# A change to a kernel

A Trainium2 kernel in raw Bass for eight cores. Each change is traced through the code before it is run; then its result is given, and at the end why.

## The inputs

From the reference program:

~~~python
kernel_name = 'mk_recurrent_d1_jaxref_1024_29ab9c'
~~~

The reference program's inputs, by name, type and shape, before any split over the cores:

~~~text
L0_attn_x: float32 [8, 2048, 1024]
L0_attn_win_f: float32 [4096, 1024]
L0_attn_wconv_f: float32 [2048, 1, 4]
L0_attn_bconv_f: float32 [2048]
L0_attn_wx_f: float32 [96, 2048]
L0_attn_wdt_f: float32 [2048, 64]
L0_attn_bdt_f: float32 [2048]
L0_attn_Alog_f: float32 [2048, 16]
L0_attn_Dp_f: float32 [2048]
L0_attn_wout_f: float32 [1024, 2048]
L0_attn_win_b: float32 [4096, 1024]
L0_attn_wconv_b: float32 [2048, 1, 4]
L0_attn_bconv_b: float32 [2048]
L0_attn_wx_b: float32 [96, 2048]
L0_attn_wdt_b: float32 [2048, 64]
L0_attn_bdt_b: float32 [2048]
L0_attn_Alog_b: float32 [2048, 16]
L0_attn_Dp_b: float32 [2048]
L0_attn_wout_b: float32 [1024, 2048]
L0_attn_wproj: float32 [1024, 2048]
L0_attn_bproj: float32 [1024]
L0_ffn_W1: float32 [4096, 1024]
L0_ffn_b1: float32 [4096]
L0_ffn_W2: float32 [1024, 4096]
L0_ffn_b2: float32 [1024]
~~~

## The kernel

This version passes the check below. Parts that the changes do not touch are left out, as marked.

~~~python
import math
import numpy as np
import ml_dtypes
from contextlib import ExitStack
import concourse.bass as bass
import concourse.mybir as mybir
from concourse.bass_utils import run_bass_kernel_spmd
F32 = mybir.dt.float32
BF16 = mybir.dt.bfloat16
AF = mybir.ActivationFunctionType
ALU = mybir.AluOpType
AX = mybir.AxisListType.X
P = 128
T, D, E, NS, RK, FF = 2048, 1024, 2048, 16, 64, 4096
TC = 512
NCH = T // TC
NET = E // P
NKD = D // P
NFT = FF // P
GN = 4
NG = NS // GN
NSTEP = 2 * NCH * NET
LEAD = 19
UR = 20
EPSQ = 1e-5
MAGIC = 12582912.0
SPCAP = 25.0
NQ = 56
FARAWAY = 1e36
ENGS = ("sync", "gpsimd", "vector", "scalar", "tensor")
class Sem:
    def __init__(self, nc, ctx, name):
        self.h = ctx.enter_context(nc.semaphore(name))
        self.name = name
        self.n = 0
class Bld:
    def __init__(self, nc):
        self.nc = nc
        self.st = {e: [] for e in ENGS}
        self.seen = {e: {} for e in ENGS}
    def wait(self, eng, *toks):
        for tok in toks:
            if tok is None:
                continue
            sem, v = tok
            if self.seen[eng].get(sem.name, 0) >= v:
                continue
            self.seen[eng][sem.name] = v
            self.st[eng].append(lambda e, h=sem.h, vv=v: e.wait_ge(h, vv))
    def op(self, eng, fn, sem=None):
        if sem is None:
            self.st[eng].append(fn)
            return None
        sem.n += 1
        self.st[eng].append(lambda e, f=fn, h=sem.h: f(e).then_inc(h, 1))
        return (sem, sem.n)
    def dma(self, eng, sem, out, in_):
        sem.n += 16
        self.st[eng].append(lambda e, o=out, i=in_, h=sem.h:
                            e.dma_start(out=o, in_=i).then_inc(h, 16))
        return (sem, sem.n)
    def flush(self):
        with self.nc.Block() as blk:
            for eng in ENGS:
                def runner(e, fns=tuple(self.st[eng])):
                    for f in fns:
                        f(e)
                getattr(blk, eng)(runner)
def build_program():
    nc = bass.Bass("TRN2", target_bir_lowering=False)
    dr = {}
    def din(name, shape):
        dr[name] = nc.dram_tensor(name, list(shape), F32, kind="ExternalInput").ap()
# ... lines 74 to 87 left out
    y_out = nc.dram_tensor("y", [T, D], F32, kind="ExternalOutput").ap()
    def scr(name, shape):
        return nc.dram_tensor(name, list(shape), BF16, kind="Internal").ap()
# ... lines 91 to 98 left out
    with ExitStack() as ctx:
        def sb(name, cols, dt=BF16, rows=P):
            return ctx.enter_context(nc.sbuf_tensor(name, [rows, cols], dt))
        def sems(name, k):
            return [Sem(nc, ctx, f"{name}{i}") for i in range(k)]
        sPE, sV, sA, sP = (Sem(nc, ctx, n) for n in ("sPE", "sV", "sA", "sP"))
# ... lines 105 to 137 left out
        uraw = sb("uraw", 2 * TC)
# ... lines 139 to 172 left out
        ps = ctx.enter_context(nc.psum_tensor("ps", [P, 8 * TC], F32))
        def bank(i):
            return ps[:, i * TC:(i + 1) * TC]
        YB, MU, MC, MB = 4, 5, 6, 7
# ... lines 177 to 183 left out
        def info(s):
            j, et = divmod(s, NET)
            fwd = j < NCH
            return j, et, fwd, (j if fwd else 2 * NCH - 1 - j), (0 if fwd else 1)
        def xn_sl(k, t0, tl):
            return xn[:, k * T + t0:k * T + t0 + tl]
# ... lines 190 to 204 left out
        def xst(i):
            if i % 10 < 6:
                return big[:, (i % 10) * 2048:(i % 10 + 1) * 2048].bitcast(F32)
            return slab[:, (i % 10 - 6) * 2048:(i % 10 - 5) * 2048].bitcast(F32)
        def xnt(i):
            o = 12288 + (i % 2) * D
            return big[:, o:o + D]
        t_x = {}
        def ln_load(i):
            if i >= 10:
                b.wait("sync", norm_v[i - 10])
            t_x[i] = b.dma("sync", sX[i % 10], xst(i), dr["x"][i * P:(i + 1) * P, :])
# ... lines 217 to 247 left out
        def ln_norm(i):
            c, q = divmod(i, 4)
            b.wait("vector", ln_tok[c], xnt_pe.get(i - 2))
            norm_v[i] = b.op("vector", lambda e, o=xnt(i), s=xst(i),
                             r=lnst[:, 96 + i:97 + i], m=lnst[:, 112 + i:113 + i]:
                             e.tensor_scalar(out=o, in0=s, scalar1=r, scalar2=m,
                                             op0=ALU.mult, op1=ALU.add), sV)
        def ln_turn(i, bk):
# ... lines 256 to 264 left out
            emptied[bk] = b.op("scalar", lambda e, i=i, pb=pb: e.activation(
                out=xn[:].rearrange("p (k t) -> p k t", k=NKD)[:, :, i * P:(i + 1) * P],
                in_=pb.rearrange("p (k t) -> p k t", k=NKD), func=AF.Copy), sA)
            if i % 4 == 3:
                xn_rdy[i // 4] = emptied[bk]
        def ln_chunk(c, banks=(0, 1, 2)):
            ln_stats(c)
            for i in range(4 * c, 4 * c + 4):
                ln_norm(i)
                ln_turn(i, banks[i % len(banks)])
        t_diag, diag_v = {}, {}
        def diag_sl(i):
            return hb[:, (i % 12) * 640:(i % 12 + 1) * 640]
        def diag_build(i):
            dst = diag_sl(i)
            b.wait("vector", t_cst, t_id, t_diag.get(i - 12),
                   conv_pe[i - 12] if 12 <= i < NET + 12 else None)
            diag_v[i] = b.op("vector", lambda e, i=i, o=dst: e.tensor_mul(
                out=o.rearrange("p (k t) -> p k t", k=5),
                in0=ident[:].unsqueeze(1).broadcast_to([P, 5, P]),
                in1=cw[:, i * 5:(i + 1) * 5].unsqueeze(2).broadcast_to([P, 5, P])), sV)
            b.wait("sync", diag_v[i])
            t_diag[i] = b.dma("sync", sDgS[i % 12], diagq[i], dst)
# ... lines 288 to 296 left out
        def win_sl(i):
            if i < 10:
                return Bsl[:, i * D:(i + 1) * D]
            if i < NET:
                return Csl[:, (i - 10) * D:(i - 9) * D]
            return win[:, (i % 3) * D:(i % 3 + 1) * D]
        def win_load(i):
# ... lines 304 to 308 left out
            sl = win_sl(i)
            src = dr["win_sl_" + "fb"[half]][xt]
            if i < NET:
                w_ld[i] = b.dma("gpsimd", sW0[i], sl, src)
                return
            prev = i - 3 if i - 3 >= NET else None
            assert prev is None or prev in w_back or prev not in w_cast
            if (j == 0 and kind == "z") or (j == 1 and kind == "u"):
                def cast():
                    b.wait("gpsimd", w_pe.get(prev), w_back.get(prev))
                    w_cast.add(i)
                    w_ld[i] = b.dma("gpsimd", sWinG[i % 3], sl, src)
                    later.append((gnow[0] + 1, lambda: win_store(i, half, xt)))
                if prev is None:
                    cast()
                else:
# ... lines 325 to 331 left out
        def win_store(i, half, xt):
            b.wait("sync", w_ld[i])
            w_back[i] = b.dma("sync", sWb[i % 3], winq[half, xt], win_sl(i))
            w_dram[(half, xt)] = w_back[i]
        def win_cast(m):
            def rows(x):
                return x[4 * m:4 * m + 4].rearrange("k p d -> (k p d)") \
                    .rearrange("(r c) -> r c", c=4 * D)
            tok = b.dma("gpsimd", sCast[m], rows(winq[1]), rows(dr["win_sl_b"]))
            for xt in range(4 * m, 4 * m + 4):
                w_dram[(1, xt)] = tok
        def proj_mm(kind, idx, bk):
            i = wpos[(kind, idx)]
            j, et, fwd, c, half = info(idx)
            b.wait("tensor", w_ld[i], xn_rdy[c], emptied.get(bk))
            for k in range(NKD):
                tok = b.op("tensor", lambda e, o=bank(bk),
                           w=win_sl(i)[:, k * P:(k + 1) * P],
                           r=xn_sl(k, c * TC, TC), st=(k == 0), sp=(k == NKD - 1):
                           e.matmul(out=o, lhsT=w, rhs=r, start=st, stop=sp),
                           sPE if k == NKD - 1 else None)
            w_pe[i] = tok
            if i >= NET:
                win_load(i + 3)
            return tok
        u_pe, u_ev, conv_pe, u_rdy = {}, {}, {}, {}
        t_dc, dskip_pe, du_t = {}, {}, {}
        def diagc_load(a):
            if NET <= a < NSTEP:
                j, et, fwd, c, half = info(a)
                b.wait("sync", t_diag[half * NET + et], conv_pe.get(a - 2))
                t_dc[a] = b.dma("sync", sDc[a % 2], diagc[:, (a % 2) * 512:(a % 2 + 1) * 512],
                                diagq[half * NET + et][:, 0:512])
        def u_mm(a, bk=MU):
            u_pe[a] = (proj_mm("u", a, bk), bk)
        def tail_sl(j, et):
            o = ((j % 2) * NET + et) * 4
            return utail[:, o:o + 3]
        def u_evac(a, eng="scalar"):
            j, et, fwd, c, half = info(a)
            tok, bk = u_pe[a]
            sem = sA if eng == "scalar" else sV
            def copy(e, o, i):
                if eng == "vector":
                    return e.tensor_copy(out=o, in_=i)
                return e.activation(out=o, in_=i, func=AF.Copy)
            b.wait(eng, tok, conv_pe.get(a - 2))
            tok = b.op(eng, lambda e, o=uraw[:, (a % 2) * TC:(a % 2 + 1) * TC],
                       i=bank(bk): copy(e, o, i), sem)
            if j % NCH != NCH - 1:
                src = bank(bk)[:, TC - 3:TC] if fwd else bank(bk)[:, 0:3]
                tok = b.op(eng, lambda e, o=tail_sl(j, et), i=src: copy(e, o, i), sem)
            u_ev[a] = emptied[bk] = tok
        def conv_mm(a, bk=MC):
            j, et, fwd, c, half = info(a)
            b.wait("tensor", u_ev[a], t_dc[a] if a >= NET else diag_v[a], emptied.get(bk))
            dgs = diagc[:, (a % 2) * 512:(a % 2 + 1) * 512] if a >= NET else diag_sl(a)
            ur = uraw[:, (a % 2) * TC:(a % 2 + 1) * TC]
            halo = j % NCH != 0
            for sft in range(4):
                dg = dgs[:, (3 - sft) * P:(4 - sft) * P]
                if fwd:
                    o, i = bank(bk)[:, sft:TC], ur[:, 0:TC - sft]
                else:
                    o, i = bank(bk)[:, 0:TC - sft], ur[:, sft:TC]
                last = sft == 3 and not halo
                tok = b.op("tensor", lambda e, o=o, i=i, w=dg, st=(sft == 0), sp=last:
                           e.matmul(out=o, lhsT=w, rhs=i, start=st, stop=sp),
                           sPE if last else None)
                if halo and sft > 0:
                    tl = tail_sl(j - 1, et)
                    if fwd:
                        o, i = bank(bk)[:, 0:sft], tl[:, 3 - sft:3]
                    else:
                        o, i = bank(bk)[:, TC - sft:TC], tl[:, 0:sft]
                    last = sft == 3
                    tok = b.op("tensor", lambda e, o=o, i=i, w=dg, sp=last:
                               e.matmul(out=o, lhsT=w, rhs=i, start=False, stop=sp),
                               sPE if last else None)
            conv_pe[a] = tok
            diagc_load(a + 2)
            return bk
        def u_sl(a):
            return uring[:, (a % UR) * TC:(a % UR + 1) * TC]
        def u_silu(a, bk=MC):
            j, et, fwd, c, half = info(a)
            b.wait("scalar", conv_pe[a], dskip_pe.get(a - UR), du_t.get(a - UR), t_cst)
            u_rdy[a] = emptied[bk] = b.op("scalar", lambda e, o=u_sl(a), i=bank(bk),
                bc=cb[:, half * 32 + et:half * 32 + et + 1]:
                e.activation(out=o, in_=i, func=AF.Silu, bias=bc), sA)
        z_pe, z_rdy, gate_v = {}, {}, {}
        def z_mm(s, bk=MU):
            z_pe[s] = proj_mm("z", s, bk)
        def z_silu(s, bk=MU):
            b.wait("scalar", z_pe[s], gate_v.get(s - 2))
            z_rdy[s] = emptied[bk] = b.op("scalar", lambda e,
                o=zb[:, (s % 2) * TC:(s % 2 + 1) * TC], i=bank(bk):
                e.activation(out=o, in_=i, func=AF.Silu), sA)
        dbc_ev, bcs, t_B, t_C = {}, {}, {}, {}
        dbu_t, cmul_v = {}, {}
# ... lines 432 to 434 left out
        def wx_load(half):
            b.wait("gpsimd", wx_pe[0])
            return b.dma("gpsimd", sWx, wx[:].rearrange("p (k m) -> p k m", k=NET),
                         dr["wx_sl_" + "fb"[half]].transpose([1, 0, 2]))
        def wdt_load(half, tok=None):
            b.wait("gpsimd", tok)
            return b.dma("gpsimd", sWdt, wdt[:], dr["wdt_" + "fb"[half]])
# ... lines 442 to 452 left out
        def bc_load_C(j, g):
            q = j * NG + g
            if q >= 5:
                b.wait("sync", cmul_v[((q - 5) // NG * NET + NET - 1) * NG + (q - 5) % NG])
            b.wait("sync", bcs[j])
            t_C[q] = b.dma("sync", sC[q % 5], Csl[:, (q % 5) * 2048:(q % 5 + 1) * 2048],
                           bc_scr[2 * (j % 2) + 1:2 * (j % 2) + 2, g * 2048:(g + 1) * 2048]
                           .unsqueeze(1).broadcast_to([1, P, 2048]))
        def dbc_mm(j, bk):
            half = 0 if j < NCH else 1
            b.wait("tensor", u_rdy[j * NET + NET - 1], t_wx[half], emptied.get(bk))
            for et in range(NET):
                tok = b.op("tensor", lambda e, o=bank(bk)[0:96, :],
                           w=wx[:, et * 96:(et + 1) * 96], r=u_sl(j * NET + et),
                           st=(et == 0), sp=(et == NET - 1):
                           e.matmul(out=o, lhsT=w, rhs=r, start=st, stop=sp),
                           sPE if et == NET - 1 else None)
            wx_pe[0] = tok
            return tok
        def dbc_evac(j, bk):
            par = j % 2
            b.wait("scalar", wx_pe[0], dl_pe.get((j - 1) * NET - 1), bcs.get(j - 2))
            dbc_ev[j] = emptied[bk] = b.op("scalar", lambda e,
                o=dbc[0:96, par * TC:(par + 1) * TC], i=bank(bk)[0:96, :]:
                e.activation(out=o, in_=i, func=AF.Copy), sA)
            bT_turn(j)
            if j >= 2:
                for g in range(NG):
                    b.wait("sync", t_B.get((j - 2) * NG + g), t_C[(j - 2) * NG + g])
            b.dma("sync", sBcS[par], bc_scr[2 * par:2 * par + 1, :],
                  dbc[RK:RK + NS, par * TC:(par + 1) * TC])
            bcs[j] = b.dma("sync", sBcS[par], bc_scr[2 * par + 1:2 * par + 2, :],
                           dbc[RK + NS:RK + 2 * NS, par * TC:(par + 1) * TC])
            bc_load_C(j, 0)
        t_diagB, diagB_n = {}, {}
        def diagB_sl(j):
            q = j * NG
            return Bsl[:, (q % 5) * 2048:(q % 5 + 1) * 2048]
        def turn(sem, out, in_, k):
            sem.n += 16
            b.st["sync"].append(lambda e, o=out.rearrange("p (k r) -> p k r", k=k), i=in_,
                                h=sem.h: e.dma_start_transpose(out=o, in_=i).then_inc(h, 16))
            return (sem, sem.n)
        def bT_turn(j):
            b.wait("sync", dbc_ev[j], t_bT.get(j - 1), t_diagB.get(j - 1))
            t_bTh[j] = turn(sBT, bTh[:], dbc[RK:RK + NS, (j % 2) * TC:(j % 2 + 1) * TC], 4)
        def bT_copy(j):
            b.wait("scalar", t_bTh[j], t_diagB.get(j - 1))
            t_bT[j] = b.op("scalar", lambda e: e.activation(out=bT[:], in_=bTh[:],
                                                            func=AF.Copy), sA)
            diagB_n[j] = 0
        t_bT, t_bTh = {}, {}
        def diagB_build(j, k):
            q = j * NG
            b.wait("scalar", t_bT[j], t_id,
                   dbu_t[((q - 5) // NG * NET + NET - 1) * NG + NG - 1] if q >= 5 else w_pe[1])
            for i in range(diagB_n[j], diagB_n[j] + k):
                pr, r = divmod(i, 8)
                tb, n = r // 2, 2 * pr + r % 2
                t_diagB[j] = b.op("scalar", lambda e, i=i, tb=tb, n=n: e.activation(
                    out=diagB_sl(j)[:, i * P:(i + 1) * P], in_=ident[:], func=AF.Identity,
                    scale=bT[:, NS * tb + n:NS * tb + n + 1]), sA)
            diagB_n[j] += k
        def dl_sl(s):
            return delta[:, (s % 3) * TC:(s % 3 + 1) * TC]
        def du_sl(s):
            return du[:, (s % 2) * TC:(s % 2 + 1) * TC]
        def dl_bank(s):
            return MC if s <= NSTEP - LEAD + 2 else MU
        def delta_mm(s):
            j, et, fwd, c, half = info(s)
            bk = dl_bank(s)
            b.wait("tensor", dbc_ev[j], t_wdt[half], emptied.get(bk))
            dl_pe[s] = b.op("tensor", lambda e, o=bank(bk), w=wdt[:, et * P:(et + 1) * P],
                            r=dbc[0:RK, (j % 2) * TC:(j % 2 + 1) * TC]:
                            e.matmul(out=o, lhsT=w, rhs=r, start=True, stop=True), sPE)
        def delta_exp(s, late=False):
            j, et, fwd, c, half = info(s)
            bk = dl_bank(s)
            b.wait("scalar", dl_pe[s], dl_rdy.get(s - 1), t_cst, t_cb2)
            if late:
                sp_e[s] = emptied[bk] = b.op("scalar", lambda e, i=bank(bk),
                    bc=cb[:, half * 32 + NET + et:half * 32 + NET + et + 1]:
                    e.activation(out=spe[:], in_=i, func=AF.Exp, bias=bc), sA)
                return
            tok = b.op("scalar", lambda e, i=bank(bk),
                       bc=cb2[:, half * NET + et:half * NET + et + 1]:
                       e.activation(out=i, in_=i, func=AF.Relu, scale=-1.0, bias=bc), sA)
            b.wait("scalar", tok)
            sp_e[s] = emptied[bk] = b.op("scalar", lambda e, i=bank(bk):
                e.activation(out=spe[:], in_=i, func=AF.Exp, scale=-1.0, bias=cst[:, 3:4]), sA)
        def delta_min(s):
            b.wait("vector", sp_e[s])
            sp_e[s] = b.op("vector", lambda e: e.tensor_scalar(
                out=spe[:], in0=spe[:], scalar1=math.exp(SPCAP), scalar2=None, op0=ALU.min), sV)
        def delta_ln(s):
            b.wait("scalar", sp_e[s], du_t.get(s - 3))
            if carried(s):
                t0 = first(s)
                dt_rdy[s] = b.op("scalar", lambda e, o=dt0[:, s % 3:s % 3 + 1]: e.activation(
                    out=o, in_=spe[:, t0:t0 + 1], func=AF.Ln, bias=1.0), sA)
            dl_rdy[s] = b.op("scalar", lambda e, o=dl_sl(s): e.activation(
                out=o, in_=spe[:], func=AF.Ln, bias=1.0), sA)
        def du_mul(s):
            b.wait("vector", dl_rdy[s], u_rdy[s], dbu_t.get((s - 2) * NG + NG - 1),
                   duT_t.get(s - 2))
            du_t[s] = b.op("vector", lambda e, o=du_sl(s), a1=dl_sl(s), a2=u_sl(s):
                           e.tensor_mul(out=o, in0=a1, in1=a2), sV)
        def delta_far(s):
            t0 = first(s)
            b.wait("gpsimd", du_t[s])
            far_t[s] = b.op("gpsimd", lambda e, o=dl_sl(s)[:, t0:t0 + 1]: e.memset(o, FARAWAY), sP)
        far_t, duT_t = {}, {}
        def duT_turn(s):
            b.wait("sync", du_t[s], e_pe.get((s - 1, 1)))
            duT_t[s] = turn(sDuT, duT[:], du_sl(s), 4)
        e_pe = {}
        def e_mm(s, p_):
            j, et, fwd, c, half = info(s)
            pi = 2 * s * NG + p_
            o = (pi % 2) * 1024
            cr = carried(s)
            b.wait("tensor", duT_t[s], t_diagB[j], scan_v.get(pi - 2),
                   emptied.get(2 * (pi % 2)) if pi < 2 else None,
                   emptied.get(2 * (pi % 2) + 1) if pi < 2 else None,
                   fixc_t[s] if cr else None)
            for k in range(4):
                for n in range(2):
                    tok = b.op("tensor", lambda e, k=k, n=n: e.matmul(
                        out=ps[:, o + n * TC + k * P:o + n * TC + (k + 1) * P],
                        lhsT=duT[:, k * P:(k + 1) * P],
                        rhs=diagB_sl(j)[:, (8 * p_ + 2 * k + n) * P:(8 * p_ + 2 * k + n + 1) * P],
                        start=(k == 0), stop=(k == 3 and not cr)),
                        sPE if k == 3 and n == 1 and not cr else None)
            if cr:
                for n in range(2):
                    t0 = o + n * TC + first(s)
                    tok = b.op("tensor", lambda e, n=n, t0=t0: e.matmul(
                        out=ps[:, t0:t0 + 1], lhsT=ident[:],
                        rhs=acar_sl(s)[:, 2 * p_ + n:2 * p_ + n + 1], start=False, stop=True),
                        sPE if n == 1 else None)
            e_pe[(s, p_)] = tok
        yacc_pe, scan_v, hcar_a, exp_a = {}, {}, {}, {}
        t_dd, t_Y = {}, {}
        def hb_sl(G):
            return hb[:, (G % 4) * 2048:(G % 4 + 1) * 2048]
# ... lines 599 to 613 left out
        def ce_half(s, h_):
            G = s * NG
            q = s // NET * NG
            b.wait("gpsimd", scan_v[2 * G + h_], hcar_a.get(G), t_C[q])
            cmul_v[G] = b.op("gpsimd", lambda e, o=hb_sl(G)[:, h_ * 1024:(h_ + 1) * 1024],
                             i=Csl[:, (q % 5) * 2048 + h_ * 1024:(q % 5) * 2048 + (h_ + 1) * 1024]:
                             e.tensor_mul(out=o, in0=o, in1=i), sP)
        def first(s):
            return 0 if info(s)[2] else TC - 1
        def exp_dA(G, n):
            s, g = divmod(G, NG)
            j, et, fwd, c, half = info(s)
            i = G * GN + n
            pi = 2 * G + n // 2
            bk = 2 * (pi % 2) + n % 2
            col = half * 256 + et * NS + g * GN + n
            if g == 0:
                b.wait("scalar", dl_rdy[s], far_t[s], yacc_pe.get(G - 4))
                dst = hb_sl(G)[:, n * TC:(n + 1) * TC]
            else:
                b.wait("scalar", dl_rdy[s], far_t[s], scan_v[pi - 2])
                dst = bank(bk)
            exp_a[i] = b.op("scalar", lambda e, o=dst, d=dl_sl(s), a=A_sb[:, col:col + 1]:
                            e.activation(out=o, in_=d, func=AF.Exp, scale=a), sA)
        def acx_sl(s):
            return acx[:, s % 2 * NS:s % 2 * NS + NS]
        def acar_sl(s):
            return acar[:, s % 2 * NS:s % 2 * NS + NS]
        def carried(s):
            return s < NSTEP and info(s)[0] % NCH != 0
        def fix_b(s):
            j, et, fwd, c, half = info(s)
            col = half * 256 + et * NS
            b.wait("scalar", dt_rdy[s], fixc_t.get(s - 2), t_A)
            fixb_t[s] = b.op("scalar", lambda e, o=acx_sl(s), a=A_sb[:, col:col + NS],
                             d=dt0[:, s % 3:s % 3 + 1]: e.activation(
                                 out=o, in_=a, func=AF.Exp, scale=d), sA)
        def fix_c(s):
            j, et, fwd, c, half = info(s)
            b.wait("gpsimd", fixb_t[s], fix_t.get((s - 2, NG - 1, 1)), e_pe.get((s - 2, 1)),
                   *[hcar_a[(s - NET) * NG + g] for g in range(NG)])
            fixc_t[s] = b.op("gpsimd", lambda e, o=acar_sl(s), i=acx_sl(s),
                             h=hcar[:, et * NS:(et + 1) * NS]:
                             e.tensor_mul(out=o, in0=i, in1=h), sP)
# ... lines 658 to 667 left out
        def scan(G, p_):
            s, g = divmod(G, NG)
            fwd = info(s)[2]
            pi = 2 * G + p_
            b.wait("vector", exp_a[2 * pi + 1])
            h = hb_sl(G)[:, p_ * 1024:(p_ + 1) * 1024]
            a = ps[:, (pi % 2) * 1024:(pi % 2 + 1) * 1024]
            if not fwd:
                h, a = h[:, ::-1], a[:, ::-1]
            d0, d1 = a, h
            if g == 0:
                b.wait("vector", e_pe[(s, p_)])
                d0, d1 = h, a
            else:
                b.wait("vector", dbu_h[pi], fix_t[(s, g, p_)] if carried(s) else None)
            scan_v[pi] = b.op("vector", lambda e: e.tensor_tensor_scan(
                out=h, data0=d0, data1=d1, initial=0.0, op0=ALU.mult, op1=ALU.add), sV)
        def h_carry(G):
            s, g = divmod(G, NG)
            j, et, fwd, c, half = info(s)
            if j % NCH == NCH - 1:
                return
            o = TC - 1 if fwd else 0
            dst = hcar[:, et * NS + g * GN:et * NS + (g + 1) * GN]
            src = hb_sl(G)[:, o:o + (GN - 1) * TC + 1:TC]
            if g == NG - 1 or g == NG - 2 and s < NQ:
                b.wait("vector", scan_v[2 * G + 1])
                hcar_a[G] = b.op("vector", lambda e: e.tensor_copy(out=dst, in_=src), sV)
            else:
                b.wait("scalar", scan_v[2 * G + 1])
                hcar_a[G] = b.op("scalar", lambda e: e.activation(out=dst, in_=src,
                                 func=AF.Copy), sA)
        def c_mul(G):
            s, g = divmod(G, NG)
            q = s // NET * NG + g
            b.wait("vector", scan_v[2 * G + 1], hcar_a.get(G), t_C[q])
            cmul_v[G] = b.op("vector", lambda e, o=hb_sl(G),
                             i=Csl[:, (q % 5) * 2048:(q % 5 + 1) * 2048]:
                             e.tensor_mul(out=o, in0=o, in1=i), sV)
        def diagd_load(s):
            if s < NSTEP:
                j, et, fwd, c, half = info(s)
                b.wait("sync", t_diag[half * NET + et], dskip_pe.get(s - 2))
                t_dd[s] = b.dma("sync", sDd[s % 2], diagd[:, (s % 2) * P:(s % 2 + 1) * P],
                                diagq[half * NET + et][:, 512:640])
        def y_acc(G):
            s, g = divmod(G, NG)
            if g == 0:
                b.wait("tensor", t_dd[s], u_rdy[s], gate_v.get(s - 1))
                dskip_pe[s] = b.op("tensor", lambda e, s=s: e.matmul(
                    out=bank(YB), lhsT=diagd[:, (s % 2) * P:(s % 2 + 1) * P],
                    rhs=u_sl(s), start=True, stop=False), sPE)
                diagd_load(s + 2)
            b.wait("tensor", cmul_v[G])
            for n in range(GN):
                tok = b.op("tensor", lambda e, r=hb_sl(G)[:, n * TC:(n + 1) * TC],
                           sp=(g == NG - 1 and n == GN - 1):
                           e.matmul(out=bank(YB), lhsT=ident[:], rhs=r, start=False,
                                    stop=sp), sPE if n == GN - 1 else None)
            yacc_pe[G] = tok
        def gate(s):
            j, et, fwd, c, half = info(s)
            b.wait("vector", yacc_pe[s * NG + NG - 1], z_rdy[s], t_Y.get(s - 2))
            ysl = yb[:, (s % 2) * TC:(s % 2 + 1) * TC]
            gate_v[s] = b.op("vector", lambda e, o=ysl, z=zb[:, (s % 2) * TC:(s % 2 + 1) * TC]:
                             e.tensor_mul(out=o, in0=bank(YB), in1=z), sV)
            b.wait("sync", gate_v[s])
            t_Y[s] = b.dma("sync", sY[s % 2], y_scr[half * NET + et][:, c * TC:(c + 1) * TC], ysl)
# ... lines 736 to 739 left out
        def q_load(i):
            if i >= 2 * len(units):
                return
            kind, k, h_ = units[i // 64 * 32 + i % 32]
            dst = qin[:, (i % 2) * D:(i % 2 + 1) * D]
            if kind == "w1":
                src = dr["w1t_sl"][k][:, h_ * D:(h_ + 1) * D]
            else:
                dst = dst.rearrange("p (k f) -> p k f", k=8)
                src = dr["w2t_sl"][8 * h_:8 * h_ + 8, :, k * P:(k + 1) * P].transpose([1, 0, 2])
            b.wait("sync", q_a.get(i - 2))
            t_qi[i] = b.dma("sync", sQi[i % 2], dst, src)
        def gam_unit(w, m):
            i = 64 * w + m
            b.wait("scalar", t_qi[i], q_a.get(i - 2), t_qo.get(32 * w + m - 2))
            sl = qin[:, (i % 2) * D:(i % 2 + 1) * D]
            q_a[i] = b.op("scalar", lambda e, o=qout[:, (i % 2) * D:(i % 2 + 1) * D], s=sl,
                          a=gacc[:, 32 * w + m:32 * w + m + 1]:
                          e.activation(out=o, in_=s, func=AF.Abs, accum_out=a), sA)
            q_load(i + 2)
        inv_rdy = {}
        def gam_final(w):
            b.wait("vector", q_a[64 * w + 31])
            tok = b.op("vector", lambda e: e.reduce_sum(out=gacc[:, 64 + w:65 + w],
                       in_=gacc[:, 32 * w:32 * w + 32], axis=AX), sV)
            b.wait("tensor", tok, emptied.get(MB))
            tok = b.op("tensor", lambda e: e.matmul(out=bank(MB)[:, 0:1], lhsT=onesf[:],
                       rhs=gacc[:, 64 + w:65 + w], start=True, stop=True), sPE)
            b.wait("vector", tok)
            tok = emptied[MB] = b.op("vector", lambda e: e.tensor_scalar(
                out=gacc[:, 66 + w:67 + w], in0=bank(MB)[:, 0:1], scalar1=1.0 / float(D * FF),
                scalar2=EPSQ, op0=ALU.mult, op1=ALU.add), sV)
            b.wait("vector", tok)
            inv_rdy[w] = b.op("vector", lambda e: e.reciprocal(out=gacc[:, 68 + w:69 + w],
                              in_=gacc[:, 66 + w:67 + w]), sV)
        def quant_a(m):
            i = m // 32 * 64 + 32 + m % 32
            w = m // 32
            sl = qin[:, (i % 2) * D:(i % 2 + 1) * D]
            b.wait("scalar", t_qi[i], inv_rdy[w])
            q_a[i] = b.op("scalar", lambda e: e.activation(out=sl, in_=sl, func=AF.Identity,
                          scale=gacc[:, 68 + w:69 + w], bias=cst[:, 1:2]), sA)
        def quant_b(m):
            i = m // 32 * 64 + 32 + m % 32
            kind, k, h_ = units[m]
            sl = qin[:, (i % 2) * D:(i % 2 + 1) * D]
            dst = qout[:, (i % 2) * D:(i % 2 + 1) * D]
            b.wait("scalar", q_a[i], t_qo.get(m - 2))
            q_a[i] = b.op("scalar", lambda e: e.activation(out=dst, in_=sl, func=AF.Sign,
                          bias=cst[:, 2:3]), sA)
            q_load(i + 2)
            b.wait("sync", q_a[i])
            if kind == "w1":
                d_, s_ = w1q[2 * h_:2 * h_ + 2, :, k, :].transpose([1, 0, 2]), \
                    dst.rearrange("p (h f) -> p h f", h=2)
            else:
                d_, s_ = w2q[k][:, 8 * h_:8 * h_ + 8, :].rearrange("p k f -> p (k f)"), dst
            t_qo[m] = b.dma("sync", sQo[m % 2], d_, s_)
            qo_at[m] = gnow[0]
# ... lines 799 to 813 left out
        def slab_ready(i):
            if i >= 2 and i - 2 not in slab_fin or 15 not in norm_v:
                return False
            kind, c, x_ = slabs[i]
            if kind in ("w1", "w2"):
                m = 8 * (x_ // 2) + 7 if kind == "w1" else 32 + 4 * x_ + 3
                return m in qo_at and gnow[0] - qo_at[m] >= 3
            return True
        def slab_piece(i, k2):
            kind, c, x_ = slabs[i]
            dst = slab[:, (i % 2) * 4096 + k2 * 1024:(i % 2) * 4096 + (k2 + 1) * 1024]
            b.wait("gpsimd", slab_pe.get(i - 2), norm_v[15])
            t_slab[i] = b.dma("gpsimd", sSlabG[i % 2], dst.rearrange("p (k f) -> p k f", k=2),
                              dr["wout_n_" + "fb"[c]][2 * k2:2 * k2 + 2, :, x_ * TC:(x_ + 1) * TC]
                              .transpose([1, 0, 2]))
            if k2 == 3:
                slab_at[i] = gnow[0]
# ... lines 831 to 856 left out
        def slab_ok(key):
            i = spos[key]
            return i in slab_at and gnow[0] - slab_at[i] >= 3
        def slab_begin(key):
            i = spos[key]
            return i, slab[:, (i % 2) * 4096:(i % 2 + 1) * 4096], t_slab[i]
        def ev_slot():
            n = ev_n[0]
            ev_n[0] += 1
            return n, ev[:, (n % 2) * TC:(n % 2 + 1) * TC]
        def wproj_piece(h_, k):
            b.wait("gpsimd", xnt_pe[15], norm_v[15])
            t_big[h_] = b.dma("gpsimd", sBigG[h_],
                              big[:, h_ * 8192 + k * D:h_ * 8192 + (k + 1) * D],
                              dr["wproj_sl"][h_ * NKD + k])
            if k == NKD - 1:
                big_at[h_] = gnow[0]
# ... lines 874 to 909 left out
            def evac():
                b.wait("scalar", tok, big_pe[0], t_cst)
                h1_a[(c, ft)] = emptied[MB] = b.op("scalar", lambda e: e.activation(
                    out=big[:, ft * TC:(ft + 1) * TC], in_=bank(MB), func=AF.Relu,
                    bias=bcols[:, ft:ft + 1]), sA)
# ... lines 915 to 931 left out
            def evac():
                n, dst = ev_slot()
                b.wait("scalar", tok, t_ev.get(n - 2), t_cst)
                emptied[MB] = b.op("scalar", lambda e: e.activation(out=dst, in_=bank(MB),
                                   func=AF.Silu, bias=bcols[:, NFT + dm:NFT + dm + 1]), sA)
                b.wait("sync", emptied[MB])
                g_st[(c, dm)] = t_ev[n] = b.dma("sync", sEv[n % 2], g_scr[c, dm], dst)
# ... lines 939 to 942 left out
        def y_load(c, part, half, et0, et1):
            j = 2 * NCH - 1 - c if half else c
            b.wait("sync", big_pe[0])
            for et in range(et0, et1)[-2:]:
                b.wait("sync", t_Y[j * NET + et])
            o = half * 8192 + et0 * TC
            t_yl[(c, part)] = b.dma("sync", sBig[part % 2],
                                    big[:, o:o + (et1 - et0) * TC]
                                    .rearrange("p (k f) -> p k f", k=et1 - et0),
                                    y_scr[half * NET + et0:half * NET + et1, :,
                                          c * TC:(c + 1) * TC].transpose([1, 0, 2]))
        def ring3(t, n):
            return t[:, (n % 3) * TC:(n % 3 + 1) * TC]
        def x_view(c, dm):
            return dr["x"][c * TC:(c + 1) * TC, dm * P:(dm + 1) * P] \
                .rearrange("(q p) f -> p q f", p=P)
        def out_loads(c, dm):
            n = out_n[0]
            out_n[0] += 1
            b.wait("sync", p_v.get(n - 3), g_st[(c, dm)], t_out.get(n - 3))
            t_g[n] = b.dma("sync", sG[n % 3], ring3(gst, n), g_scr[c, dm])
            t_xo[n] = b.dma("sync", sXo[n % 3], ring3(xo, n).rearrange("p (q f) -> p q f", q=4),
                            x_view(c, dm))
            return n
# ... lines 967 to 985 left out
        def out_p(c, dm, n, bk):
            b.wait("vector", out_acc[(c, dm)], t_g[n], tr_pe.get(n - 3), t_cst)
            p_v[n] = emptied[bk] = b.op("vector", lambda e: e.scalar_tensor_tensor(
                out=ring3(pst, n), in0=bank(bk),
                scalar=bcols[:, NFT + NKD + dm:NFT + NKD + dm + 1],
                in1=ring3(gst, n), op0=ALU.add, op1=ALU.mult), sV)
        def out_tr(n, bk):
            b.wait("tensor", p_v[n], emptied.get(bk))
            for q in range(4):
                tr_pe[n] = b.op("tensor", lambda e, q=q: e.transpose(
                    out=bank(bk).bitcast(BF16)[:, q * P:(q + 1) * P],
                    in_=ring3(pst, n)[:, q * P:(q + 1) * P], identity=ident[:]),
                    sPE if q == 3 else None)
        def out_add(c, dm, n, bk, xsl=None):
# ... lines 1000 to 1009 left out
        def half_sl(m):
            return slab[:, (m % 4) * 2048:(m % 4 + 1) * 2048]
# ... lines 1012 to 1023 left out
        def part_sl(dm):
            return xn[:, dm * T + TC:dm * T + 3 * TC].bitcast(F32)
# ... lines 1026 to 1037 left out
            def evac():
                b.wait("scalar", tok, t_cst)
                t_part[dm] = emptied[MB] = b.op("scalar", lambda e: e.activation(
                    out=part_sl(dm), in_=bank(MB), func=AF.Identity,
                    bias=bcols[:, NFT + NKD + dm:NFT + NKD + dm + 1]), sA)
            return evac
        def last_x(dm):
            return big[:, dm * 2 * TC:(dm + 1) * 2 * TC].bitcast(F32)
        def last_g(dm):
            return xn[:, dm * T + 3 * TC:dm * T + 4 * TC]
        def last_loads():
            b.wait("sync", half_pe[NKD - 1])
            for dm in range(NKD):
                b.wait("sync", g_st[(0, dm)])
                t_xo[("x", dm)] = b.dma("sync", sLx[dm],
                                        last_x(dm).rearrange("p (q f) -> p q f", q=4),
                                        x_view(0, dm))
                t_g[("x", dm)] = b.dma("sync", sLg[dm], last_g(dm), g_scr[0, dm])
# ... lines 1056 to 1069 left out
        def last_p(dm, n, bk, tok):
            b.wait("vector", tok, t_part[dm])
            t = emptied[bk] = b.op("vector", lambda e: e.tensor_add(
                out=part_sl(dm), in0=bank(bk), in1=part_sl(dm)), sV)
            b.wait("vector", t, t_g[("x", dm)], tr_pe.get(n - 3))
            p_v[n] = b.op("vector", lambda e: e.tensor_mul(
                out=ring3(pst, n), in0=part_sl(dm), in1=last_g(dm)), sV)
# ... lines 1077 to 1089 left out
        tok = b.op("scalar", lambda e: e.activation(out=A_sb[:], in_=A_sb[:], func=AF.Exp), sA)
# ... lines 1091 to 1139 left out
        for pr in range(2):
            t_diagB[0] = b.op("vector", lambda e, pr=pr: e.tensor_mul(
# ... lines 1142 to 1144 left out
                in1=bTh[:].rearrange("p (k n) -> p k n", k=4)[:, :, 2 * pr:2 * pr + 2]
                .unsqueeze(3).broadcast_to([P, 4, 2, P])), sV)
        duT_turn(0)
        for i in range(2 * NET - 12, 2 * NET):
# ... lines 1149 to 1166 left out
        snow = [0]
        act_evacs = []
        silu_evacs = []
        posts = []
        def out_tail(c, dm, n, bk):
            out_p(c, dm, n, bk)
            out_tr(n, bk)
            posts.append(lambda: out_add(c, dm, n, bk))
        def out_unit(c, dm, part, st):
            if part == 0:
                bk = (MB, MC)[dm % 2] if snow[0] > NSTEP - LEAD else MB
                while posts and st.get("bk") == bk:
                    posts.pop(0)()
                st["bk"] = bk
                st["n"] = out_loads(c, dm)
            bk = st["bk"]
            out_mm(c, dm, part, bk)
            if part in (1, 2) and posts:
                posts.pop(0)()
            if part == 3:
                posts.append(lambda n=st["n"]: out_tail(c, dm, n, bk))
        def pe_units():
            while xnt_pe.get(15) is None:
                yield None
            for k in range(NKD):
                drip.append(lambda k=k: wproj_piece(0, k))
            yield None
            for k in range(NKD):
                drip.append(lambda k=k: wproj_piece(1, k))
            for h_ in range(2):
                while h_ not in big_at or gnow[0] - big_at[h_] < 3:
                    yield None
                for et in range(NET):
                    for hf in range(2):
                        while not slab_ok(("wp", h_, et // 4)):
                            yield None
                        yield (1, lambda h_=h_, et=et, hf=hf: wp_unit(h_, et, hf))
            for c in range(NCH):
                for ft in range(NFT):
                    while not slab_ok(("w1", c, ft // 4)):
                        yield None
                    yield (1, lambda c=c, ft=ft: ffn1_unit(c, ft))
                for dm in range(NKD):
                    while not slab_ok(("w2", c, dm)):
                        yield None
                    while gslot[0] != 0 or jnow[0]:
                        yield None
                    for part in range(4):
                        yield (2, lambda c=c, dm=dm, part=part: ffn2_unit(c, dm, part))
            st = {}
            for c in (3, 2, 1):
                while snow[0] < (2 * NCH - 1 - c) * NET + NET + 1:
                    yield None
                g0 = gnow[0]
                y_load(c, 0, 0, 0, NET)
                y_load(c, 1, 1, 0, NET)
                while gnow[0] - g0 < 4:
                    yield None
                st["bk"] = st.get("bk")
                for dm in range(NKD):
                    while not slab_ok(("out", c, dm)):
                        yield None
                    for part in range(4):
                        yield (3, lambda c=c, dm=dm, part=part: out_unit(c, dm, part, st))
                    if snow[0] <= NSTEP - LEAD:
                        yield None
                        yield None
            y_load(0, 0, 0, 0, NET)
            for m in range(4):
                half_load(m)
            for dm in range(NKD):
                for part in range(2):
                    while part == 0 and (dm not in half_at or gnow[0] - half_at[dm] < 3):
                        yield None
                    yield (1 if part else 4, lambda dm=dm, part=part: half_unit(dm, part))
            last_loads()
            while True:
                yield "end"
        pe_it = pe_units()
        def act_stream():
            for w in range(2):
                for m in range(32):
                    yield lambda m=m: gam_unit(w, m)
                yield lambda: gam_final(w)
                for m in range(32 * w, 32 * w + 32):
                    yield lambda m=m: quant_a(m)
                    yield lambda m=m: quant_b(m)
        act_it = act_stream()
        un = [None]
        def background():
            un[0] = next(pe_it)
            if un[0] is None or un[0] == "end":
                return False
            evac = un[0][1]()
            if evac is not None:
                (act_evacs if un[0][0] == 1 else silu_evacs).append(evac)
            return True
        last_b = [None]
        for s in range(NSTEP):
            j, et, fwd, c, half = info(s)
            us = u_of[s]
            jd = (s + LEAD - 1) // NET if s >= 3 and (s + LEAD) % NET == 0 and \
                s + LEAD <= NSTEP else None
            snow[0] = s
            newb = (s + LEAD - 2) // NET if s >= 4 and (s - 1 + LEAD) % NET == 0 and \
                s - 1 + LEAD <= NSTEP else None
            oldb = last_b[0]
            last_b[0] = newb
            jnow[0] = jd not in (None, 2 * NCH - 1)
            G0 = s * NG
            more = s + 1 < NSTEP
            last_u = jd == 2 * NCH - 1
            def group(g):
                gslot[0] = g
                gnow[0] = G0 + g
                slab_poll()
                if drip:
                    drip.pop(0)()
                while later and later[0][0] <= G0 + g:
                    later.pop(0)[1]()
            def pe_background(g):
                if len(us) == 2 or not (jd is None or last_u or g in (0, 3)):
                    return
                background()
                if un[0] is not None and un[0] != "end" and un[0][0] == 4:
                    background()
                if un[0] is not None and un[0] != "end" and un[0][0] == 3:
                    if s > NSTEP - LEAD or g % 2:
                        background()
                elif posts:
                    posts.pop(0)()
            def evacs():
                for f in act_evacs:
                    f()
                act_evacs.clear()
            def quant(k):
                for _ in range(k):
                    f = next(act_it, None)
                    if f is not None:
                        f()
            group(0)
            e_mm(s, 1)
            scan(G0, 0)
            if s >= 1:
                for a in u_of[s - 1][:1]:
                    u_silu(a)
                for a in u_of[s - 1][1:]:
                    u_silu(a, MB)
                z_silu(s)
                for f in silu_evacs:
                    f()
                silu_evacs.clear()
            evacs()
            if s in (1, 2):
                ln_chunk(s + 1, (MB,))
            if s >= 1:
                h_carry(G0 - 1)
                c_mul(G0 - 1)
                y_acc(G0 - 1)
            pe_background(0)
            if more:
                du_mul(s + 1)
                duT_turn(s + 1)
            opened = [du_t[s + 1] if more else cmul_v[G0 - 1]]
# ... lines 1331 to 1341 left out
            if s >= 1:
                gate(s - 1)
            if et == NET - 1 and j + 1 < 2 * NCH:
                bc_load_B(j + 1, 1)
                bc_load_B(j + 1, 2)
            if 18 <= s < 42 and s % 3 == 0:
                win_cast((s - 18) // 3)
            if more:
                delta_far(s + 1)
                if carried(s + 1):
                    fix_c(s + 1)
            dbu_half(G0 + 2, 1, *opened)
            if carried(s):
                fix_add(s, 2, 0, 1)
            group(1)
            h_carry(G0)
            exp_dA(G0 + 1, 2)
            exp_dA(G0 + 1, 3)
            scan(G0 + 1, 0)
            ce_half(s, 0)
            ce_half(s, 1)
            dbu_half(G0 + 3, 0)
            if carried(s):
                fix_add(s, 3, 0)
            while casts:
                casts.pop(0)()
            evacs()
            if jd is not None and not last_u:
                dbc_mm(jd, MB)
            pe_background(1)
            if s == NSTEP - 1:
                assert un[0] == "end"
                y_load(0, 1, 1, 0, NET - 1)
            exp_dA(G0 + 2, 0)
            exp_dA(G0 + 2, 1)
            scan(G0 + 1, 1)
            if newb is not None:
                bT_copy(newb)
            if s + 2 < NSTEP:
                delta_exp(s + 2, s < NQ)
            evacs()
            for a in us:
                u_evac(a, "vector" if s < NQ else "scalar")
            if last_u:
                dbc_evac(jd, MU)
            group(2)
            scan(G0 + 2, 0)
            h_carry(G0 + 1)
            exp_dA(G0 + 2, 2)
            exp_dA(G0 + 2, 3)
            exp_dA(G0 + 3, 0)
            exp_dA(G0 + 3, 1)
            pe_background(2)
            y_acc(G0)
            evacs()
            if oldb is not None:
                diagB_build(oldb, 8)
            quant(1 if s > 4 else 0)
            c_mul(G0 + 1)
            y_acc(G0 + 1)
            opened = [cmul_v[G0 + 1]]
            if s < NQ:
                delta_min(s + 2)
                opened = [sp_e[s + 2]]
            if et == NET - 1 and j + 1 < 2 * NCH:
                bc_load_B(j + 1, 3)
                bc_load_C(j + 1, 1)
                bc_load_C(j + 1, 2)
            if more:
                z_mm(s + 1)
            for a in us[:1]:
                conv_mm(a)
            for a in us[1:]:
                conv_mm(a, MB)
            scan(G0 + 2, 1)
            dbu_half(G0 + 3, 1, *opened)
            if carried(s):
                fix_add(s, 3, 1)
            dbu_half(G0 + 5, 0)
            group(3)
            scan(G0 + 3, 0)
            if s + 2 < NSTEP:
                delta_ln(s + 2)
                if carried(s + 2):
                    fix_b(s + 2)
            if s >= NQ:
                h_carry(G0 + 2)
            exp_dA(G0 + 3, 2)
            exp_dA(G0 + 3, 3)
            if jd is not None and not last_u:
                dbc_evac(jd, MB)
            quant(1 if s else 0)
            if more:
                e_mm(s + 1, 0)
            if s < NQ:
                h_carry(G0 + 2)
            c_mul(G0 + 2)
            y_acc(G0 + 2)
            pe_background(3)
            if more:
                exp_dA(G0 + 4, 0)
                exp_dA(G0 + 4, 1)
            if newb is not None:
                diagB_build(newb, 8)
            quant(2 if s else 0)
            if more:
                exp_dA(G0 + 4, 2)
                exp_dA(G0 + 4, 3)
            scan(G0 + 3, 1)
            dbu_half(G0 + 5, 1, cmul_v[G0 + 2])
            if more and carried(s + 1):
                fix_add(s + 1, 1, 0, 1)
            dbu_half(G0 + 6, 0)
            while casts:
                casts.pop(0)()
            if et == NET - 1 and j + 1 < 2 * NCH:
                bc_load_C(j + 1, 3)
            if s == (NCH - 1) * NET + NET - LEAD:
                t_wx[1] = wx_load(1)
            if s == NCH * NET - 3:
                t_wdt[1] = wdt_load(1, dl_pe[NCH * NET - 1])
            if s == 0:
                q_load(0)
                q_load(1)
        GL = NSTEP * NG - 1
        c_mul(GL)
        y_acc(GL)
        gate(NSTEP - 1)
        assert not posts and not act_evacs
        emptied[0] = scan_v[2 * GL + 1]
        prev = None
        for dm in range(NKD):
# ... lines 1474 to 1476 left out
            last_p(dm, n, bk, last_mm(dm, bk))
            if prev is not None:
                out_tr(prev[1], prev[2])
                out_add(0, *prev)
# ... lines 1481 to 1487 left out
_PROG = None
def _get_prog():
    global _PROG
    if _PROG is None:
        _PROG = build_program()
    return _PROG
def kernel(**inputs):
    f32 = np.float32
    def cc(a):
        return np.ascontiguousarray(a, dtype=f32)
# ... lines 1498 to 1537 left out
~~~

## The check

Each version is built for the chip and then run in the instruction-level simulator with its race detector on. The run must end, and the outputs must be finite and agree with the reference within bounds. A version can fail by a data race, a semaphore race, a deadlock, NaN or inf, wrong values, a read of memory that it has not written, or a refusal by the build. The simulator fills memory that was never written with NaN and refuses most reads of bytes that still belong to an earlier tile.

## Change 1, to the kernel above

~~~diff
--- before.py
+++ after.py
@@ -367,20 +367,16 @@
         def tail_sl(j, et):
             o = ((j % 2) * NET + et) * 4
             return utail[:, o:o + 3]
-        def u_evac(a, eng="scalar"):
+        def u_evac(a):
             j, et, fwd, c, half = info(a)
             tok, bk = u_pe[a]
-            sem = sA if eng == "scalar" else sV
-            def copy(e, o, i):
-                if eng == "vector":
-                    return e.tensor_copy(out=o, in_=i)
-                return e.activation(out=o, in_=i, func=AF.Copy)
-            b.wait(eng, tok, conv_pe.get(a - 2))
-            tok = b.op(eng, lambda e, o=uraw[:, (a % 2) * TC:(a % 2 + 1) * TC],
-                       i=bank(bk): copy(e, o, i), sem)
+            b.wait("scalar", tok, conv_pe.get(a - 2))
+            tok = b.op("scalar", lambda e, o=uraw[:, (a % 2) * TC:(a % 2 + 1) * TC],
+                       i=bank(bk): e.activation(out=o, in_=i, func=AF.Copy), sA)
             if j % NCH != NCH - 1:
                 src = bank(bk)[:, TC - 3:TC] if fwd else bank(bk)[:, 0:3]
-                tok = b.op(eng, lambda e, o=tail_sl(j, et), i=src: copy(e, o, i), sem)
+                tok = b.op("scalar", lambda e, o=tail_sl(j, et), i=src: e.activation(
+                    out=o, in_=i, func=AF.Copy), sA)
             u_ev[a] = emptied[bk] = tok
         def conv_mm(a, bk=MC):
             j, et, fwd, c, half = info(a)
@@ -690,7 +686,7 @@
             o = TC - 1 if fwd else 0
             dst = hcar[:, et * NS + g * GN:et * NS + (g + 1) * GN]
             src = hb_sl(G)[:, o:o + (GN - 1) * TC + 1:TC]
-            if g == NG - 1 or g == NG - 2 and s < NQ:
+            if g == NG - 1 :
                 b.wait("vector", scan_v[2 * G + 1])
                 hcar_a[G] = b.op("vector", lambda e: e.tensor_copy(out=dst, in_=src), sV)
             else:
@@ -1372,6 +1368,7 @@
             if s == NSTEP - 1:
                 assert un[0] == "end"
                 y_load(0, 1, 1, 0, NET - 1)
+            quant(1 if s > 4 else 0)
             exp_dA(G0 + 2, 0)
             exp_dA(G0 + 2, 1)
             scan(G0 + 1, 1)
@@ -1381,7 +1378,7 @@
                 delta_exp(s + 2, s < NQ)
             evacs()
             for a in us:
-                u_evac(a, "vector" if s < NQ else "scalar")
+                u_evac(a)
             if last_u:
                 dbc_evac(jd, MU)
             group(2)
@@ -1396,7 +1393,7 @@
             evacs()
             if oldb is not None:
                 diagB_build(oldb, 8)
-            quant(1 if s > 4 else 0)
+            quant(1 if s else 0)
             c_mul(G0 + 1)
             y_acc(G0 + 1)
             opened = [cmul_v[G0 + 1]]
@@ -1424,8 +1421,7 @@
                 delta_ln(s + 2)
                 if carried(s + 2):
                     fix_b(s + 2)
-            if s >= NQ:
-                h_carry(G0 + 2)
+            h_carry(G0 + 2)
             exp_dA(G0 + 3, 2)
             exp_dA(G0 + 3, 3)
             if jd is not None and not last_u:
@@ -1433,8 +1429,6 @@
             quant(1 if s else 0)
             if more:
                 e_mm(s + 1, 0)
-            if s < NQ:
-                h_carry(G0 + 2)
             c_mul(G0 + 2)
             y_acc(G0 + 2)
             pe_background(3)
@@ -1443,7 +1437,7 @@
                 exp_dA(G0 + 4, 1)
             if newb is not None:
                 diagB_build(newb, 8)
-            quant(2 if s else 0)
+            quant(1 if s else 0)
             if more:
                 exp_dA(G0 + 4, 2)
                 exp_dA(G0 + 4, 3)
~~~

### Trace

1. The diff, in order.
 - `u_evac`: the `eng` argument goes. The copies bank → `uraw` and bank → `utail` always run on scalar and count on `sA`.
 - `h_carry`: g = 2 leaves vector for scalar when s < NQ = 56. It touches `hcar` and `hb_sl`.
 - Group 1: a new `quant(1 if s > 4 else 0)` sits between `pe_background(1)` and `exp_dA(G0 + 2, 0)`.
 - The caller becomes `u_evac(a)`.
 - Group 2: the quant becomes `1 if s else 0`.
 - Group 3: `h_carry(G0 + 2)` is always before `exp_dA(G0 + 3, 2)`, and the later call goes.
 - Group 3, last quant: 2 becomes 1.

2. `u_evac`. The wait is `b.wait("scalar", tok, conv_pe.get(a - 2))`, so the bank is full and the `uraw` slot a % 2 has been read. For a = 20, slot 0 waits on conv 18. Both copies are fp32 PSUM to SBUF, which ScalarE may do. `u_ev[a] = emptied[bk] = tok` takes the last copy's `sA` count, and increments arrive in the strict FIFO of that engine, so the earlier copy is covered. `conv_mm` waits on `u_ev[a]` on tensor. This piece holds for a = 20, for a middle a = 70 and for the last a = 127, where j = 7 skips the tail copy.

3. `h_carry` at g = 2. Does a consumer miss the new engine? `c_mul` waits on `hcar_a.get(G)` and is called after it, and `fix_c` waits on `hcar_a[(s - NET) * NG + g]` for all four g. The token carries `sA`, so both waits follow it. The columns of g are disjoint from those of the other groups. Its own source wait, `scan_v[2 * G + 1]`, is on scalar now.

4. Can the earlier scalar wait lock? For s = 10, G0 = 40, `h_carry(42)` waits on `scan_v[85]`. Vector issues that scan in group 2 after `exp_dA(42, 3)` is already on scalar. Ahead of it on vector are `c_mul(41)` and `delta_min(12)`, whose `sp_e[12]` comes from `delta_exp` in group 1 on scalar. All of these precede the blocking wait. The next scalar item, `exp_dA(43, 2)`, waits on `scan_v[87 - 2]` = `scan_v[85]` too. No cycle appears here.

5. Quant counts. Before: s = 1..4 takes 0 + 1 + 2 = 3, and later steps take 1 + 1 + 2 = 4. After: s = 1..4 takes 0 + 1 + 1 + 1 = 3, and later steps take 4. The per-step totals agree; only the place of each item moves. For s > 4 the slots are now group 1, group 2, and group 3 twice.

6. Which items land in the new slot? `act_stream` yields 32 `gam_unit`, then `gam_final(0)` as item 32, then 64 quant items (33..96), then gam items 97..128, then `gam_final(1)` as item 129. Items 0..11 go in s = 1..4. Step s ≥ 5 starts at 12 + 4(s - 5). For s = 10 that is 32, so `gam_final(0)` is the first item of s = 10 and is called from the new site. For item 129, s = 34 starts at 128, so it is the second item, in group 2 after `evacs()`.

7. Ordinary items in the new slot touch `qin`, `qout` and `gacc` with waits on `t_qi`, `q_a.get(i - 2)`, `t_qo`. `quant_a` for s = 11 starts from item 36 and waits on `inv_rdy[0]`, set earlier. `q_load(i + 2)` waits on `q_a.get(i)`. These waits move with the calls, so their order is sound. `qo_at` is at most a group or so earlier, and the DMA consumers behind it are in partly unseen code.

8. What does `gam_final` touch? It issues `b.wait("tensor", tok, emptied.get(MB))`, a matmul into `bank(MB)[:, 0:1]` with `start=True`, and a vector read of that column, and sets `emptied[MB]`. It is correct only if no result lies in bank 7 whose evacuation has not been issued yet: `emptied[MB]` names the last issued evacuation, not a pending one.

9. Is MB clean at the two sites? The old site followed `pe_background(2)`, `y_acc(G0)` and `evacs()`, so every pending closure had been issued. The new site follows `pe_background(1)` directly. The next `evacs()` comes only after `delta_exp(s + 2, ...)`. The printed evacuations of MB are deferred closures: `emptied[MB] = b.op("scalar", ...)` runs inside `evac()`, which `background()` only appends to `act_evacs`.

10. Is a unit in flight at s = 10, group 1 (gnow = 41)? `xnt_pe[15]` should be present from s = 2, when `ln_chunk(3)` runs. The eight pieces of `wproj_piece(0, k)` drip one per group, to about gnow = 24, and three groups later `wp_unit` may start, given its slab. There are 64 such units at no more than one a group, so the first cannot be followed by the last before about gnow = 90. They are tagged 1, so a returned closure goes to `act_evacs`. `wp_unit` and `slab_poll` are left out, so its bank is not printed; banks 0..3 hold the scans, 4 is YB, 5 and 6 serve u/z and conv/delta, which leaves 7.

11. Could `len(us) == 2` at s = 10 save it by skipping `pe_background`? `u_of` and the `u_mm` calls are not printed. In that case two u results wait for the `u_evac` loop, which is also after the new site. MC is taken for `delta_exp(12)` just before, since `dl_bank(12)` is MC, so the second u result would most naturally sit in MB. The same conflict then arises with `u_evac`.

12. The machine at s = 10: tensor writes bank 7 with the unit's matmuls, then waits for vector's `reduce_sum` and the old `emptied[MB]`, and writes column 0 of bank 7. Scalar later reads all of bank 7 with the unit's own token as its only wait on tensor. Nothing orders that read against the gam matmul's write, nor against vector's read of `bank(MB)[:, 0:1]`. The PSUM page of the Trainium skill says TensorE, ScalarE and VectorE on the same bank and quadrant at once raise a collision, and disjoint columns do not help. Column 0 may also be overwritten before evacuation, a second symptom.

13. Weighing. The engine moves close in steps 2 to 4 and the counts in step 5. `gam_final(0)` lands before the pending MB evacuation in step 6, with the reservation that the unit body is unseen. The forecast is an unordered access pair on PSUM bank 7 at s = 10, met before any comparison of values; wrong values would rank second.

Verdict before the run: it fails with a data race (chance of passing: 30 in 100).

### Result

The version failed with a data race.

~~~text
PsumBankConflict: PSUM bank conflict (core 0): Activation READ(ps) and the earlier PE WRITE(ps) both use PSUM bank 7, partitions 0-31, and nothing orders them: the earlier instruction is PE instruction #1107 and engine Activation is only synchronized with PE instructions through #1106.
Prior Instruction I-19679 :  PE Matmult out=[dt.float32@ps_set+3584:[[4096, 128], [1, 1]]] in=[dt.float32@gacc_set+64:[[72, 128], [1, 1]], dt.float32@onesf_set:[[128, 128], [1, 128]]] start_tensor_calc=True stop_tensor_calc=True tile_size=(128, 128) tile_position=(0, 0)  update:S[sPE]++1
Current Instruction I-12589 : ACT Activation out=[dt.bfloat16@ev_set:[[1024, 128], [1, 512]]] in=[dt.float32@ps_set+3584:[[4096, 128], [1, 512]], 0, 1, 0] func=ActivationFunctionType.Copy  update:S[sA]++1
~~~

## Trying a fix

Steps 6, 9 and 12 found it: PE #1107 is the `gacc` matmul of `gam_final(0)`, and Activation, synchronized only through #1106, reads bank 7 into `ev` afterwards. Pending evacuations must be issued before the new quant; flushing there keeps its place.

~~~diff
--- before.py
+++ after.py
@@ -1369,4 +1369,5 @@
                 assert un[0] == "end"
                 y_load(0, 1, 1, 0, NET - 1)
+            evacs()
             quant(1 if s > 4 else 0)
             exp_dA(G0 + 2, 0)
~~~

The evacuation now sets `emptied[MB]` before `gam_final(0)` waits on it, so the matmul follows the read. Every wait still names an operation issued earlier, so no cycle arises. `gam_final(1)` falls in group 2 of s = 34 behind an existing `evacs()`. The remaining risk is a left-out consumer that relied on the old engine of the tail copies or on the quant timing; that weighs less than the closed fault. Chance of passing: 82 in 100.

The patched version passed the check.

The run bears out the cause and the flush cures the fault. Left-out lines of the unit are taken to record its evacuation in `emptied[MB]`. The flush runs in all steps, though only s = 10 needs it, and gives up issuing that evacuation after the `exp_dA` and `delta_exp` calls. `evacs()` leaves `silu_evacs` pending, a second place to guard if `gam_final` moves again. The patched version was not run on a chip.

## Why change 1 failed

The rule is the one the PSUM page of the Trainium skill gives: two engines on one bank and quadrant at once collide, disjoint columns included. Before the change the call stood in group 2 behind `evacs()`, so the unit's evacuation was already issued when `gam_final(0)` took its wait. A chip could be harmed too, by a collision or by column 0 overwritten before its evacuation (not run).

The trace in hindsight. The verdict was right; steps 6, 8 and 12 decided it, with what step 9 says of the new site.

Step 7 is false in "`quant_a` for s = 11 starts from item 36": item 33 is `quant_a(0)`, already in s = 10, and item 36 is `quant_b(1)`. Nothing hangs on it.

Step 9 is false in detail where it says that `background()` only appends to `act_evacs`, and it infers too much when it takes `evacs()` to have issued every pending closure. A closure from a unit whose tag is not 1 goes to `silu_evacs`, which `evacs()` does not flush. Its sentence that the printed evacuations of MB are deferred closures is false too: `dbc_evac(jd, MB)` and `u_silu(a, MB)` are direct calls, which `evacs()` does not issue either. The verdict stands, because the units at s = 10 carry tag 1, `jd` is None there, and any `u_silu(a, MB)` of that step is issued in group 0. At s = 34 no unit of tag 2 can have begun: its first `w2` slab needs `quant_b(35)`, which comes after `gam_final(1)`.

Step 10 inferred the bank by elimination because `wp_unit` is left out; the message confirms bank 7. Step 11 guessed at `u_of`; the destination `ev_set` shows that the reported reader was not `u_evac`. The second symptom of step 12, column 0 overwritten, is closed in the patched version too, since the evacuation is issued first.

To carry over. When a call that writes a shared PSUM bank is moved in a builder with deferred evacuations, check at the new site that no evacuation of that bank is still to be issued, by a pending closure or by a later direct call, since `emptied[bank]` names only evacuations already issued. Count generator items to find which one lands there.
